# A change to a kernel

A Trainium2 kernel in Tile for eight cores. Each change is traced through the code before it is run; then its result is given, and at the end why.

## The inputs

From the reference program:

~~~python
kernel_name = 'mk_adaln_d1_jaxref_r8_658952'
_drawn_inputs = setup_float32
def setup_float32(seed: int=0):
    np.random.seed(seed)
    _w = jnp.asarray
    def _L0_attn_setup():
        import jax, jax.numpy as jnp
        import numpy as np
        D = 128
        key = jax.random.key(0)
        k0, k1, k2, k3 = jax.random.split(key, 4)
        x = jax.random.normal(k0, (4, 256, D), dtype=jnp.float32)
        Wk = jax.random.normal(k1, (D, D), dtype=jnp.float32) * 0.02
        Wq = jax.random.normal(k2, (D, D), dtype=jnp.float32) * 0.02
        Wv = jax.random.normal(k3, (D, D), dtype=jnp.float32) * 0.02
        return {'x': x, 'Wk': Wk, 'Wq': Wq, 'Wv': Wv}
    _L0_attn_in = _L0_attn_setup()
    def _L0_ffn_setup():
        import jax, jax.numpy as jnp
        import numpy as np
        B, S, H, E, K = (2, 128, 128, 8, 2)
        F = 4 * H
        key = jax.random.key(0)
        ks = jax.random.split(key, 8)
        std = 0.02
        return {'x': jax.random.normal(ks[0], (B, S, H), jnp.float32), 'gate_w': jax.random.normal(ks[1], (E, H), jnp.float32) * (std / np.sqrt(H)), 'gate_bias': jnp.zeros((E,), jnp.float32), 'Wu': jax.random.normal(ks[2], (E, F, H), jnp.float32) * std, 'bu': jnp.zeros((E, F), jnp.float32), 'Wd': jax.random.normal(ks[3], (E, H, F), jnp.float32) * std, 'bd': jnp.zeros((E, H), jnp.float32), 'sWu': jax.random.normal(ks[4], (F, H), jnp.float32) * std, 'sbu': jnp.zeros((F,), jnp.float32), 'sWd': jax.random.normal(ks[5], (H, F), jnp.float32) * std, 'sbd': jnp.zeros((H,), jnp.float32)}
    _L0_ffn_in = _L0_ffn_setup()
    _L0_c = _w((lambda *s: np.random.randn(*s).astype(np.float32) * 0.05)(2, 128))
    _L0_wmod = _w((lambda *s: np.random.randn(*s).astype(np.float32) * 0.05)(128, 6 * 128) * 128 ** (-0.5))
    _d = {'L0_attn_x': _L0_attn_in['x'], 'L0_attn_Wk': _L0_attn_in['Wk'], 'L0_attn_Wq': _L0_attn_in['Wq'], 'L0_attn_Wv': _L0_attn_in['Wv'], 'L0_ffn_gate_w': _L0_ffn_in['gate_w'], 'L0_ffn_gate_bias': _L0_ffn_in['gate_bias'], 'L0_ffn_Wu': _L0_ffn_in['Wu'], 'L0_ffn_bu': _L0_ffn_in['bu'], 'L0_ffn_Wd': _L0_ffn_in['Wd'], 'L0_ffn_bd': _L0_ffn_in['bd'], 'L0_ffn_sWu': _L0_ffn_in['sWu'], 'L0_ffn_sbu': _L0_ffn_in['sbu'], 'L0_ffn_sWd': _L0_ffn_in['sWd'], 'L0_ffn_sbd': _L0_ffn_in['sbd'], 'L0_c': _L0_c, 'L0_wmod': _L0_wmod}
    _x0 = _d['L0_attn_x']
    _d['L0_attn_x'] = jax.random.normal(jax.random.fold_in(jax.random.key(0), 1), (2, 2048, 128), dtype=_x0.dtype)
    del _x0
    return _d
def setup_float32(seed=0):
    import zlib
    import numpy as np
    out = dict(_drawn_inputs(seed))
    spreads = {'L0_ffn_gate_bias': (0.0, 0.352),
     'L0_ffn_bu': (0.0, 0.8),
     'L0_ffn_bd': (0.0, 0.467),
     'L0_ffn_sbu': (0.0, 0.8),
     'L0_ffn_sbd': (0.0, 2.0)}
    factors = {'L0_attn_Wk': 8.0,
     'L0_attn_Wq': 8.0,
     'L0_attn_Wv': 8.0,
     'L0_ffn_gate_w': 5.202,
     'L0_ffn_Wu': 6.016,
     'L0_ffn_Wd': 5.437,
     'L0_ffn_sWu': 8.0,
     'L0_ffn_sWd': 8.0,
     'L0_c': 2.695,
     'L0_wmod': 2.765}
    for name, (base, spread) in spreads.items():
        noise = np.random.default_rng([zlib.crc32(name.encode()), seed]).standard_normal(out[name].shape)
        drawn = base * np.exp(spread * noise) if base else spread * noise
        out[name] = jnp.asarray(drawn.astype(out[name].dtype))
    for name, factor in factors.items():
        out[name] = (out[name] * factor).astype(out[name].dtype)
    return out
def setup_inputs():
    return {k: jnp.asarray(v).astype(jnp.bfloat16) for k, v in setup_float32(0).items()}
~~~

## The kernel

This version passes the check below.

~~~python
import numpy as np
import ml_dtypes
import concourse.bass as bass
from concourse import mybir
from concourse.libnrt import PhysicalAddress, get_dma_mask_from_physical, logical_to_physical_core_id
from contextlib import ExitStack
BF = mybir.dt.bfloat16
F32 = mybir.dt.float32
I32 = mybir.dt.int32
ALU = mybir.AluOpType
ACTF = mybir.ActivationFunctionType
AX = mybir.AxisListType
NEG = -1e30
def input_shard_spec():
    eight = ("core_a", "core_b", "hbm")
    return {
        "L0_attn_x": ("core_a", None, None),
        "L0_c": ("core_a", None),
        "L0_ffn_Wu": (eight, None, None),
        "L0_ffn_Wd": (eight, None, None),
    }
def _mask_table():
    def tok(i):
        return 256 * (i // 2) + 2 * np.arange(128) + (i % 2)
    t = np.zeros((4, 2, 128, 4, 128), np.float32)
    for j in range(4):
        q = tok(j)
        for i in range(4):
            bad = tok(i)[:, None] > q[None, :]
            t[j, 0, :, i, :] = np.where(bad, NEG, 0.0)
            t[j, 1, :, i, :] = np.where(bad.T, NEG, 0.0)
    return t.reshape(4, 2, 128, 512).astype(ml_dtypes.bfloat16)
def kernel(tc, ins, outs):
    nc = tc.nc
    x = ins["L0_attn_x"][0]
    out = outs[0]
    G8 = [list(range(8))]
    masks = nc.inline_tensor(_mask_table(), name="mask_table")
    with ExitStack() as es:
        cp = es.enter_context(tc.tile_pool(name="cp", bufs=1))
        wp = es.enter_context(tc.tile_pool(name="wp", bufs=3))
        psA = es.enter_context(tc.psum_pool(name="psA", bufs=3))
        psB = es.enter_context(tc.psum_pool(name="psB", bufs=3))
        psO = es.enter_context(tc.psum_pool(name="psO", bufs=2))
        ET = mybir.EngineType
        ALL = {ET.PE, ET.Activation, ET.DVE, ET.Pool, ET.SP}
        manual = ExitStack()
        manual.enter_context(tc.manual_schedule(engines=ALL))
        ident = cp.tile([128, 128], BF, name="ident")
        nc.gpsimd.memset(ident[:], 0.0)
        nc.gpsimd.affine_select(
            out=ident[:], in_=ident[:], compare_op=ALU.not_equal, fill=1.0, base=0,
            pattern=[[-1, 128]], channel_multiplier=1,
        )
        epsT = cp.tile([128, 1], F32, name="epsT")
        nc.gpsimd.memset(epsT[:], 1e-5)
        identP = cp.tile([128, 128], BF, name="identP")
        nc.gpsimd.tensor_scalar(identP[:], ident[:], -1.0 / 128.0, None, ALU.add)
        cT = cp.tile([128, 1], BF, name="cT")
        xg = [cp.tile([128, 4, 128], BF, name=f"xg{g}") for g in range(4)]
        wmod = cp.tile([128, 768], BF, name="wmod")
        wqkv = cp.tile([128, 3, 128], BF, name="wqkv")
        def load_x(eng, g):
            eng.dma_start(
                out=xg[g][:].rearrange("p (b u) d -> p b u d", u=2),
                in_=x[512 * g : 512 * (g + 1), :].rearrange("(b p u) d -> p b u d", p=128, u=2),
            )
        nc.scalar.preload_act_table_set("natural_log_exp_and_others")
        nc.scalar.dma_start(out=cT[:], in_=ins["L0_c"].rearrange("o d -> d o"))
        nc.scalar.dma_start(out=wmod[:, 0:256], in_=ins["L0_wmod"][:, 0:256])
        nc.scalar.dma_start(out=wqkv[:, 0], in_=ins["L0_attn_Wq"][:, :])
        pid = nc.sync.partition_id()
        jp = pid % 4
        xqb = cp.tile([128, 4, 128], BF, name="xqb")
        nc.sync.dma_start(
            out=xqb[:],
            in_=x[:, :].rearrange("(s b p u) d -> b u p s d", s=4, b=2, u=2)[bass.ds(jp // 2, 1), bass.ds(jp % 2, 1)].rearrange(
                "b u p s d -> (b u p) s d"
            ),
        )
        nc.sync.dma_start(out=wqkv[:, 1], in_=ins["L0_attn_Wk"][:, :])
        load_x(nc.sync, 0)
        nc.sync.dma_start(out=wmod[:, 256:768], in_=ins["L0_wmod"][:, 256:768])
        load_x(nc.sync, 1)
        mk = cp.tile([128, 512], BF, name="mk")
        nc.sync.dma_start(out=mk[:], in_=masks[bass.ds(jp, 1), 0, :, :].rearrange("o p f -> (o p) f"))
        load_x(nc.sync, 2)
        load_x(nc.sync, 3)
        swun = cp.tile([128, 4, 128], BF, name="swun")
        nc.sync.dma_start(out=swun[:], in_=ins["L0_ffn_sWu"][:, :].rearrange("(n p) d -> p n d", p=128))
        swdn = cp.tile([128, 512], BF, name="swdn")
        nc.sync.dma_start(out=swdn[:], in_=ins["L0_ffn_sWd"][:, :])
        mk7 = cp.tile([128, 7, 512], BF, name="mk7")
        nc.sync.dma_start(out=mk7[:, 3], in_=masks[bass.ds(jp, 1), 1, :, :].rearrange("o p f -> (o p) f"))
        nc.gpsimd.dma_start(out=wqkv[:, 2], in_=ins["L0_attn_Wv"][:, :])
        wun = cp.tile([128, 4, 128], BF, name="wun")
        nc.gpsimd.dma_start(out=wun[:], in_=ins["L0_ffn_Wu"][0].rearrange("(n p) d -> p n d", p=128))
        wdn = cp.tile([128, 512], BF, name="wdn")
        nc.gpsimd.dma_start(out=wdn[:], in_=ins["L0_ffn_Wd"][0])
        misc = cp.tile([44, 128], BF, name="misc")
        nc.gpsimd.dma_start(out=misc[0:32, :], in_=ins["L0_ffn_bu"][:, :].rearrange("e (n p) -> (e n) p", p=128))
        nc.gpsimd.dma_start(out=misc[32:36, :], in_=ins["L0_ffn_sbu"][:].rearrange("(n p) -> n p", p=128))
        nc.gpsimd.dma_start(out=misc[36:44, :], in_=ins["L0_ffn_gate_w"][:, :])
        bd9 = cp.tile([9, 128], BF, name="bd9")
        nc.gpsimd.dma_start(out=bd9[0:8, :], in_=ins["L0_ffn_bd"][:, :])
        nc.gpsimd.dma_start(out=bd9[8:9, :], in_=ins["L0_ffn_sbd"][:].unsqueeze(0))
        gbias = cp.tile([128, 8], BF, name="gbias")
        nc.gpsimd.dma_start(out=gbias[:], in_=ins["L0_ffn_gate_bias"][:].unsqueeze(0).to_broadcast([128, 8]))
        ident32 = cp.tile([128, 128], F32, name="ident32")
        nc.gpsimd.tensor_copy(ident32[:], ident[:])
        wt = cp.tile([128, 4, 9], F32, name="wt")
        nc.gpsimd.memset(wt[:, :, 8:9], 0.1)
        def stats(src, pairs, name):
            t = cp.tile([128, pairs, 6], F32, name=f"st_{name}")
            for b in range(pairs):
                nc.vector.bn_stats(t[:, b], src(b).rearrange("p u d -> p d u"))
            return t
        def rstd(t, pairs, name):
            r = cp.tile([128, pairs, 2], F32, name=f"rs_{name}")
            nc.scalar.activation(r[:], t[:, :, 2::3], ACTF.Ln, scale=1.0 / 128.0, bias=epsT[:])
            nc.scalar.activation(r[:], r[:], ACTF.Exp, scale=-0.5)
            return r
        def normalise(eng, dst, src, st, rs, i):
            b, u = divmod(i, 2)
            eng.tensor_scalar(dst, src, st[:, b, 1 + 3 * u : 2 + 3 * u], rs[:, b, u : u + 1], ALU.subtract, ALU.mult)
        wz = cp.tile([128, 512], BF, name="wz")
        nc.vector.memset(wz[:], 0.0)
        pwarm = [psA.tile([128, 512], F32, name="pwarm", tag="a")]
        def warm(n, w=128):
            for _ in range(n):
                nc.tensor.matmul(pwarm[0][:, 0:w], lhsT=wz[:, 0:128], rhs=wz[:, 0:w], start=True, stop=True)
        xT = [cp.tile([128, 512], BF, name=f"xT{g}") for g in range(4)]
        V = [cp.tile([128, 4, 129], BF, name=f"V{g}") for g in range(4)]
        for g in range(4):
            nc.vector.memset(V[g][:, :, 128:129], 1.0)
        st = [None] * 4
        rs = [None] * 4
        def kstats(g):
            st[g] = stats(lambda b: xg[g][:, 2 * b : 2 * b + 2, :], 2, f"k{g}")
        def tr4(src):
            pz = psB.tile([128, 512], BF, name="pz", tag="b")
            for i in range(4):
                nc.tensor.transpose(pz[:, i * 128 : (i + 1) * 128], src[:, i], ident[:])
            return pz
        def trw(up, dn, pool=psB, tag="b"):
            pt = pool.tile([128, 1024], BF, name="pt", tag=tag)
            for n in range(4):
                nc.tensor.transpose(pt[:, n * 128 : (n + 1) * 128], up[:, n, :], ident[:])
            for n in range(4):
                nc.tensor.transpose(pt[:, 512 + n * 128 : 512 + (n + 1) * 128], dn[:, n * 128 : (n + 1) * 128], ident[:])
            return pt
        ee = cp.tile([128, 3], F32, name="ee")
        warm(7, 512)
        nc.scalar.activation(ee[:, 0:1], cT[:], ACTF.Exp, scale=-1.0)
        nc.vector.tensor_scalar(ee[:, 1:2], ee[:, 0:1], 1.0, None, ALU.add)
        nc.vector.reciprocal(ee[:, 2:3], ee[:, 1:2])
        sc = cp.tile([128, 1], BF, name="sc")
        nc.vector.tensor_tensor(sc[:], ee[:, 2:3], cT[:], ALU.mult)
        sc2 = cp.tile([128, 128], BF, name="sc2")
        nc.vector.tensor_scalar(sc2[:], sc[:].to_broadcast([128, 128]), 2.0, None, ALU.mult)
        pc = psB.tile([128, 8], F32, name="pc", tag="b")
        for n, idx in enumerate((1, 0)):
            nc.tensor.matmul(pc[:, n : n + 1], lhsT=wmod[:, idx * 128 : (idx + 1) * 128], rhs=sc[:], start=True, stop=True)
        mods = cp.tile([128, 4], F32, name="mods")
        nc.vector.tensor_scalar(mods[:, 0:1], pc[:, 0:1], 1.0, None, ALU.add)
        nc.vector.tensor_copy(mods[:, 1:2], pc[:, 1:2])
        stq = stats(lambda b: xqb[:, 2 * b : 2 * b + 2, :], 2, "q")
        warm(3, 512)
        TP = cp.tile([128, 128], BF, name="TP")
        nc.vector.tensor_scalar(TP[:], identP[:], mods[:, 0:1], None, ALU.mult)
        sab = cp.tile([128, 128], BF, name="sab")
        nc.vector.tensor_copy(sab[:], mods[:, 1:2].to_broadcast([128, 128]))
        rsq = rstd(stq, 2, "q")
        pw = psB.tile([128, 512], F32, name="pw", tag="b")
        nc.tensor.matmul(pw[:, 0:128], lhsT=wqkv[:, 0], rhs=TP[:], start=True, stop=True)
        nc.tensor.matmul(pw[:, 128:256], lhsT=wqkv[:, 1], rhs=TP[:], start=True, stop=True)
        nc.tensor.matmul(pw[:, 256:257], lhsT=wqkv[:, 0], rhs=sab[:, 0:1], start=True, stop=True)
        AA = cp.tile([128, 257], BF, name="AA")
        nc.scalar.copy(AA[:], pw[:, 0:257])
        gab = cp.tile([128, 256], F32, name="gab")
        gsg = cp.tile([128, 256], F32, name="gsg")
        ga2 = cp.tile([128, 256], F32, name="ga2")
        pzx0 = psA.tile([128, 512], BF, name="pzx0", tag="a")
        for i in range(4):
            nc.tensor.transpose(pzx0[:, i * 128 : (i + 1) * 128], xg[0][:, i], ident[:])
        pM = psB.tile([128, 132], F32, name="pM", tag="b")
        nc.tensor.matmul(pM[:, 0:128], lhsT=AA[:, 0:128], rhs=AA[:, 128:256], start=True, stop=True)
        nc.tensor.matmul(pM[:, 128:129], lhsT=AA[:, 128:256], rhs=AA[:, 256:257], start=True, stop=True)
        M = cp.tile([128, 128], BF, name="M")
        m0 = cp.tile([128, 1], F32, name="m0")
        zq = cp.tile([128, 4, 128], BF, name="zq")
        for i in range(4):
            r = rsq[:, i // 2, i % 2 : i % 2 + 1]
            nc.vector.tensor_scalar(zq[:, i], xqb[:, i], r, None, ALU.mult)
        nc.scalar.copy(xT[0][:], pzx0[:])
        nc.scalar.mul(M[:], pM[:, 0:128], 1.0 / np.sqrt(128.0))
        nc.scalar.mul(m0[:], pM[:, 128:129], 1.0 / np.sqrt(128.0))
        pzq = []
        for h in range(2):
            pz = psB.tile([128, 256], BF, name="pzq", tag="b")
            for k in range(2):
                nc.tensor.transpose(pz[:, k * 128 : (k + 1) * 128], zq[:, 2 * h + k], ident[:])
            pzq.append(pz)
        ptm = trw(wun, wdn, psO, "o")
        mine = cp.tile([128, 1024], BF, name="mine")
        zqT = cp.tile([128, 512], BF, name="zqT")
        nc.vector.tensor_copy(zqT[:, 0:256], pzq[0][:])
        nc.scalar.copy(zqT[:, 256:512], pzq[1][:])
        kstats(0)
        G = cp.tile([128, 512], BF, name="G")
        pG = [psA.tile([128, 256], F32, name="pG0", tag="a"), psB.tile([128, 256], F32, name="pG1", tag="b")]
        for h in range(2):
            nc.tensor.matmul(pG[h][:], lhsT=M[:], rhs=zqT[:, 256 * h : 256 * (h + 1)], start=True, stop=True)
        nc.vector.tensor_scalar(G[:, 0:256], pG[0][:], m0[:], None, ALU.add)
        nc.scalar.activation(G[:, 256:512], pG[1][:], ACTF.Identity, bias=m0[:])
        pg = psO.tile([128, 264], F32, name="pg", tag="o")
        nc.tensor.matmul(pg[:, 0:128], lhsT=sc2[:], rhs=wmod[:, 256:384], start=True, stop=True)
        nc.tensor.matmul(pg[:, 128:256], lhsT=sc2[:], rhs=wmod[:, 640:768], start=True, stop=True)
        for n, idx in ((256, 3), (257, 4)):
            nc.tensor.matmul(pg[:, n : n + 1], lhsT=wmod[:, idx * 128 : (idx + 1) * 128], rhs=sc[:], start=True, stop=True)
        pwv = psB.tile([128, 256], F32, name="pwv", tag="b")
        nc.tensor.matmul(pwv[:, 0:128], lhsT=TP[:], rhs=wqkv[:, 2], start=True, stop=True)
        nc.tensor.matmul(pwv[:, 128:256], lhsT=sab[:], rhs=wqkv[:, 2], start=True, stop=True)
        warm(1, 512)
        pgs = cp.tile([128, 256], F32, name="pgs")
        nc.vector.tensor_copy(pgs[:], pg[:, 0:256])
        rs[0] = rstd(st[0], 2, "k0")
        mT = cp.tile([128, 44], F32, name="mT")
        nc.vector.scalar_tensor_tensor(ga2[:, 0:128], pgs[:, 0:128], -1.0, pgs[:, 0:128], ALU.mult, ALU.max)
        nc.vector.tensor_scalar(gsg[:, 0:128], pgs[:, 0:128], 0.0, 0.5, ALU.is_ge, ALU.subtract)
        kstats(1)
        nc.vector.scalar_tensor_tensor(gab[:, 0:128], ga2[:, 0:128], 0.5, gsg[:, 0:128], ALU.max, ALU.mult)
        nc.vector.tensor_scalar(mods[:, 3:4], pg[:, 257:258], 1.0, None, ALU.add)
        nc.vector.tensor_copy(mods[:, 2:3], pg[:, 256:257])
        gbB = cp.tile([128, 128], BF, name="gbB")
        WV = cp.tile([128, 128], BF, name="WV")
        nc.vector.tensor_tensor(WV[:], pwv[:, 0:128], gab[:, 0:128], ALU.mult)
        cst = cp.tile([128, 128], F32, name="cst")
        nc.vector.tensor_tensor(cst[:], pwv[:, 128:256], gab[:, 0:128], ALU.mult)
        every = cp.tile([128, 8, 1024], BF, name="every")
        xqc = cp.tile([128, 4, 128], F32, name="xqc")
        def values(g):
            pv_ = psB.tile([128, 4, 128], F32, name="pv_", tag="b")
            for i in range(4):
                nc.tensor.matmul(pv_[:, i], lhsT=xT[g][:, i * 128 : (i + 1) * 128], rhs=WV[:], start=True, stop=True)
            return pv_
        def values_out(g, pv_):
            nc.vector.tensor_tensor(
                V[g][:, :, 0:128], pv_[:], rs[g][:].rearrange("p b u -> p (b u)").unsqueeze(2).to_broadcast([128, 4, 128]), ALU.mult
            )
        poA = psO.tile([128, 3, 129], F32, name="poA", tag="o")
        poB = psO.tile([128, 1, 129], F32, name="poB", tag="o")
        def scores(ps, g, i, W):
            blk = slice(i * 128, (i + 1) * 128)
            if g in (0, 3):
                nc.tensor.matmul(ps[:, 0:128], lhsT=ident[:], rhs=mk[:, blk], start=True, stop=False)
                nc.tensor.matmul(ps[:, 0:128], lhsT=xT[g][:, blk], rhs=G[:, g * 128 : (g + 1) * 128], start=False, stop=True)
                if g == 0:
                    nc.tensor.matmul(ps[:, 128:W], lhsT=xT[g][:, blk], rhs=G[:, 128:512], start=True, stop=True)
            else:
                nc.tensor.matmul(ps[:, 0:W], lhsT=xT[g][:, blk], rhs=G[:, g * 128 : 512], start=True, stop=True)
        def pv(g, i, pT):
            for s in list(range(g + 1, 4)) + [g]:
                po, c = (poA if s < 3 else poB), s % 3
                first = (g, i) == (0, 0) and s in (1, 3)
                last = (g, i, s) in ((2, 3, 2), (3, 3, 3))
                nc.tensor.matmul(
                    po[:, c], lhsT=pT[:, (s - g) * 128 : (s - g + 1) * 128], rhs=V[g][:, i], start=first, stop=last,
                )
        h2T = cp.tile([128, 512], BF, name="h2T")
        h2T32 = cp.tile([128, 512], F32, name="h2T32")
        x2 = cp.tile([128, 4, 128], F32, name="x2")
        lg = cp.tile([128, 4, 8], F32, name="lg")
        rl = cp.tile([128, 4], F32, name="rl")
        bad = cp.tile([128, 4], BF, name="bad")
        good = cp.tile([128, 4], F32, name="good")
        nbad = cp.tile([1, 1], I32, name="nbad")
        onesc = cp.tile([128, 1], BF, name="onesc")
        nc.vector.memset(onesc[:], 1.0)
        def check(po, h):
            sl = slice(3 * h, 3 + h)
            nc.vector.tensor_scalar(good[:, sl], po[:, :, 128], 1e-30, None, ALU.is_ge)
            yield
            nc.vector.scalar_tensor_tensor(good[:, sl], po[:, :, 128], 1e30, good[:, sl], ALU.is_le, ALU.mult)
            yield
        def after(po, h):
            sl = slice(3 * h, 3 + h)
            nc.vector.reciprocal(rl[:, sl], po[:, :, 128])
            yield
            for s in range(3 * h, 3 + h):
                nc.vector.scalar_tensor_tensor(x2[:, s], po[:, s % 3, 0:128], rl[:, s : s + 1], xqc[:, s], ALU.mult, ALU.add)
            sl = slice(2 * h, 2 * h + 2)
            yield
            st2 = stats(lambda b: x2[:, sl, :], 1, f"x2{h}")
            yield
            rs2 = rstd(st2, 1, f"x2{h}")
            if h == 1:
                nc.scalar.preload_act_table_set("gelu_and_others")
            yield
            z2 = cp.tile([128, 2, 128], F32, name=f"zz{h}")
            for k in range(2):
                normalise(nc.vector, z2[:, k], x2[:, 2 * h + k], st2, rs2, k)
                yield
            for k in range(2):
                c = 256 * h + 128 * k
                nc.tensor.transpose(pzz[0][:, c : c + 128], z2[:, k], ident32[:])
            yield
        def h2_bf16():
            nc.scalar.activation(h2T[:], pzz[0][:], ACTF.Identity, scale=mods[:, 3:4], bias=mods[:, 2:3])
        def h2_f32(h):
            c = slice(256 * h, 256 * h + 256)
            nc.vector.tensor_scalar(h2T32[:, c], pzz[0][:, c], mods[:, 3:4], mods[:, 2:3], ALU.mult, ALU.add)
        def gate(h):
            sl = slice(2 * h, 2 * h + 2)
            pl = psB.tile([128, 2, 8], F32, name="pl", tag="b")
            for k in range(2):
                s = 2 * h + k
                nc.tensor.matmul(pl[:, k], lhsT=h2T32[:, 128 * s : 128 * (s + 1)], rhs=mT[:, 36:44], start=True, stop=True)
            nc.vector.tensor_tensor(lg[:, sl], pl[:], gbias[:].unsqueeze(1).to_broadcast([128, 2, 8]), ALU.add)
            for k in range(2):
                nc.vector.max(m8[:, 2 * h + k], lg[:, 2 * h + k])
        m8 = cp.tile([128, 4, 8], F32, name="m8")
        dum = cp.tile([128, 1], F32, name="dum")
        shw = cp.tile([128, 1024], BF, name="shw")
        mk01 = cp.tile([128, 512], BF, name="mk01")
        nc.vector.tensor_scalar(mk01[:], mk[:], -1.0, None, ALU.is_ge)
        full = [cp.tile([128, 8, 128], BF, name=f"full{s}") for s in range(4)]
        units = [(g, i) for g in range(4) for i in range(4)]
        pss = {}
        pts = {}
        def unit_scores(n):
            g, i = units[n]
            pss[n] = psA.tile([128, 512], F32, name="ps", tag="a")
            scores(pss[n], g, i, 128 * (4 - g))
        def unit_exp(n):
            g, i = units[n]
            W = 128 * (4 - g)
            pts[n] = wp.tile([128, 512], BF, name="pT", tag="pT", bufs=8)
            nc.scalar.activation(pts[n][:, 0:W], pss[n][:, 0:W], ACTF.Exp, scale=rs[g][:, i // 2, i % 2 : i % 2 + 1])
            if g in (1, 2):
                (nc.gpsimd if n < 10 else nc.vector).tensor_tensor(pts[n][:, 0:128], pts[n][:, 0:128], mk01[:, i * 128 : (i + 1) * 128], ALU.mult)
        def unit_pv(n):
            pv(*units[n], pts[n])
        def unit(n, *pvs):
            if n < 16:
                unit_scores(n)
                unit_exp(n)
            for m in pvs:
                unit_pv(m)
        def scale_wd(W):
            Wv = W.rearrange("p (n h) -> p n h", h=128)
            nc.gpsimd.tensor_tensor(Wv, Wv, gbB[:].unsqueeze(1).to_broadcast([128, 4, 128]), ALU.mult)
        A = after(poA, 0)
        B = after(poB, 1)
        unit(0)
        pz1 = tr4(xg[1])
        unit(1)
        nc.scalar.copy(mine[:, 0:512], ptm[:, 0:512])
        nc.vector.tensor_copy(xT[1][:], pz1[:])
        unit(2)
        nc.scalar.copy(mine[:, 512:1024], ptm[:, 512:1024])
        gather = ExitStack()
        cc = gather.enter_context(tc.collective(replica_groups=G8, shared_outs=[every[:]], sems=1))
        inc = cc.remote_dma_broadcast_einops(every[:], mine[:], remote_sem=cc.sems[0], repeat="R p f -> S p R f")
        for s in range(4):
            nc.gpsimd.tensor_tensor(xqc[:, s], xqb[:, s], cst[:], ALU.add)
        unit(3)
        rs[1] = rstd(st[1], 2, "k1")
        pv0 = values(0)
        values_out(0, pv0)
        pv1 = values(1)
        unit(4)
        kstats(2)
        values_out(1, pv1)
        pz2_ = tr4(xg[2])
        rs[2] = rstd(st[2], 2, "k2")
        unit(16, 0)
        unit(5, 1, 2)
        nc.vector.tensor_copy(xT[2][:], pz2_[:])
        kstats(3)
        unit(6, 3)
        pv2 = values(2)
        values_out(2, pv2)
        rs[3] = rstd(st[3], 2, "k3")
        unit(7, 4)
        pz3 = tr4(xg[3])
        nc.vector.tensor_copy(xT[3][:], pz3[:])
        unit(8, 5)
        unit(9, 6)
        pm = psB.tile([128, 48], BF, name="pm", tag="b")
        nc.tensor.transpose(pm[:, 0:44], misc[0:44, :], ident[0:44, 0:44])
        nc.vector.tensor_copy(mT[:], pm[:, 0:44])
        pv3 = values(3)
        values_out(3, pv3)
        unit(10, 7)
        unit(11, 8)
        unit(12, 9)
        unit(13, 10, 11)
        CA = check(poA, 0)
        CB = check(poB, 1)
        next(A)
        next(CA)
        next(A)
        next(A)
        unit(14, 12)
        unit(15)
        pts_ = trw(swun, swdn)
        unit(16, 13, 14, 15)
        nc.scalar.copy(shw[:, 0:512], pts_[:, 0:512])
        nc.scalar.mul(shw[:, 512:1024], pts_[:, 512:1024], 0.1)
        next(A)
        next(B)
        next(CB)
        next(B)
        next(CA)
        next(B)
        next(CB)
        next(A)
        next(A)
        nc.vector.tensor_scalar(bad[:], good[:], -1.0, 1.0, ALU.mult, ALU.add)
        pwarm[0] = psA.tile([128, 512], F32, name="pwarm", tag="a")
        warm(8, 512)
        pzz = [psB.tile([128, 512], F32, name="pzz", tag="b")]
        next(A)
        next(B)
        next(B)
        next(B)
        pn = psB.tile([1, 4], F32, name="pn", tag="b")
        nc.tensor.matmul(pn[:], lhsT=onesc[:], rhs=bad[:], start=True, stop=True)
        nc.vector.tensor_reduce(nbad[:], pn[:], AX.X, ALU.max)
        next(B)
        h2_bf16()
        nc.gpsimd.tensor_scalar(gsg[:, 128:256], pgs[:, 128:256], 0.0, 0.5, ALU.is_ge, ALU.subtract)
        nc.gpsimd.tensor_tensor(ga2[:, 128:256], pgs[:, 128:256], gsg[:, 128:256], ALU.mult)
        nc.gpsimd.tensor_scalar(ga2[:, 128:256], ga2[:, 128:256], 0.25, 2.0, ALU.max, ALU.mult)
        nc.gpsimd.tensor_tensor(gbB[:], ga2[:, 128:256], gsg[:, 128:256], ALU.mult)
        nc.gpsimd.tensor_tensor(bd9[:], bd9[:], gbB[0:9, :], ALU.mult)
        scale_wd(shw[:, 512:1024])
        cc.wait_inc(cc.sems[0], inc, acquire=[every[:]])
        gather.close()
        for e in range(8):
            scale_wd(every[:, e, 512:1024])
        for f in full:
            nc.gpsimd.memset(f[:], 0.0)
        manual.close()
        def slow():
            zfT = []
            for g in range(4):
                zf = wp.tile([128, 4, 128], BF, name="zf", tag="zf")
                for i in range(4):
                    normalise(nc.vector, zf[:, i], xg[g][:, i], st[g], rs[g], i)
                pz = tr4(zf)
                t = cp.tile([128, 512], BF, name=f"zfT{g}")
                nc.vector.tensor_copy(t[:], pz[:])
                zfT.append(t)
            nc.gpsimd.memset(mk7[:, 0:3], 0.0)
            nc.gpsimd.memset(mk7[:, 4:7], NEG)
            mk7f = mk7[:].rearrange("p n k -> p (n k)")
            x2f = x2[:].rearrange("p s d -> p (s d)")
            xqf = xqc[:].rearrange("p s d -> p (s d)")
            with tc.For_i(0, 4) as s:
                mx = wp.tile([128, 4], F32, name="mx", tag="mx")
                pss = []
                for g in range(4):
                    ps = (psA if g < 3 else psB).tile([128, 512], F32, name="ps", tag="a" if g < 3 else "b")
                    nc.tensor.matmul(ps[:], lhsT=G[:, bass.ds(s * 128, 128)], rhs=zfT[g][:], start=True, stop=True)
                    sm_ = wp.tile([128, 512], F32, name="sm_", tag="sm_", bufs=4)
                    nc.vector.tensor_tensor(sm_[:], ps[:], mk7f[:, bass.ds((g + 3) * 512 - s * 512, 512)], ALU.add)
                    nc.vector.reduce_max(mx[:, g : g + 1], sm_[:], AX.X)
                    pss.append(sm_)
                negm = wp.tile([128, 1], F32, name="negm", tag="negm")
                nc.vector.tensor_reduce(negm[:], mx[:], AX.X, ALU.max, negate=True)
                po = psO.tile([128, 129], F32, name="po", tag="o")
                for g in range(4):
                    p = wp.tile([128, 512], BF, name="pT", tag="pT", bufs=8)
                    nc.scalar.activation(p[:], pss[g][:], ACTF.Exp, bias=negm[:])
                    pt = psB.tile([128, 512], BF, name="ptt", tag="b")
                    for i in range(4):
                        nc.tensor.transpose(pt[:, i * 128 : (i + 1) * 128], p[:, i * 128 : (i + 1) * 128], ident[:])
                    pT = wp.tile([128, 512], BF, name="pT", tag="pT", bufs=8)
                    nc.vector.tensor_copy(pT[:], pt[:])
                    for i in range(4):
                        nc.tensor.matmul(po[:], lhsT=pT[:, i * 128 : (i + 1) * 128], rhs=V[g][:, i], start=(g == 0 and i == 0), stop=(g == 3 and i == 3))
                r = wp.tile([128, 1], F32, name="r1", tag="r1")
                nc.vector.reciprocal(r[:], po[:, 128:129])
                nc.vector.scalar_tensor_tensor(
                    x2f[:, bass.ds(s * 128, 128)], po[:, 0:128], r[:], xqf[:, bass.ds(s * 128, 128)], ALU.mult, ALU.add
                )
                xs = x2f[:, bass.ds(s * 128, 128)]
                st2 = wp.tile([128, 1, 6], F32, name="sst", tag="sst")
                nc.vector.bn_stats(st2[:, 0], xs.unsqueeze(1).to_broadcast([128, 2, 128]).rearrange("p u d -> p d u"))
                rs2 = rstd(st2, 1, "slow")
                z2 = wp.tile([128, 128], F32, name="sz2", tag="sz2")
                normalise(nc.vector, z2[:], xs, st2, rs2, 0)
                nc.tensor.transpose(pzz[0][:, bass.ds(s * 128, 128)], z2[:], ident32[:])
            h2_bf16()
            nc.scalar.activation(dum[:], h2T[:, 511:512], ACTF.Gelu)
        nb = nc.values_load(nbad[0:1, 0:1], min_val=0, max_val=512, skip_runtime_bounds_check_because="a count of at most 512 queries")
        with tc.If(nb > 0):
            slow()
        manual = ExitStack()
        manual.enter_context(tc.manual_schedule(engines=ALL))
        acc = cp.tile([128, 4, 128], F32, name="acc")
        th = cp.tile([128, 4, 8], F32, name="th")
        sel = cp.tile([128, 4, 8], F32, name="sel")
        sm = cp.tile([128, 4], F32, name="sm")
        wb = cp.tile([128, 4, 9], BF, name="wb")
        wT = cp.tile([9, 512], BF, name="wT")
        def weights():
            nc.vector.tensor_tensor(sel[:], lg[:], m8[:, :, 1:2].to_broadcast([128, 4, 8]), ALU.is_ge)
            nc.vector.scalar_tensor_tensor(th[:], th[:], 1.0, sel[:], ALU.add, ALU.mult)
            nc.vector.tensor_reduce(sm[:], th[:], AX.X, ALU.add)
            nc.vector.tensor_scalar(sm[:], sm[:], 2e-6, None, ALU.add)
            nc.vector.reciprocal(sm[:], sm[:])
            nc.vector.tensor_tensor(wt[:, :, 0:8], th[:], sm[:].unsqueeze(2).to_broadcast([128, 4, 8]), ALU.mult)
            nc.vector.tensor_copy(wb[:], wt[:])
        def W_of(e):
            return shw if e == 8 else every[:, e, :]
        class Piece:
            def __init__(self, e, s0, s1):
                self.e, self.s0, self.s1 = e, s0, s1
            def up(self, k):
                if k == 0:
                    self.a1 = wp.tile([128, 4, 512], BF, name="a1", tag="a1")
                c = slice(128 * self.s0, 128 * self.s1)
                n = 128 * (self.s1 - self.s0)
                pu = psA.tile([128, 512], F32, name="pu", tag="a")
                nc.tensor.matmul(pu[:, 0:n], lhsT=W_of(self.e)[:, k * 128 : (k + 1) * 128], rhs=h2T[:, c], start=True, stop=True)
                nc.scalar.activation(self.a1[:, k, c], pu[:, 0:n], ACTF.Gelu, bias=mT[:, 4 * self.e + k : 4 * self.e + k + 1])
            def down(self, k):
                if k == 0:
                    self.py = psO.tile([128, 4, 128], F32, name="py", tag="o")
                W = W_of(self.e)[:, 512 + k * 128 : 512 + (k + 1) * 128]
                for s in range(self.s0, self.s1):
                    nc.tensor.matmul(
                        self.py[:, s], lhsT=self.a1[:, k, s * 128 : (s + 1) * 128], rhs=W,
                        start=(k == 0 and s == self.s0), stop=(k == 3 and s == self.s1 - 1),
                    )
        def accumulate(p, base, dst=None):
            for s in range(p.s0, p.s1):
                d = acc[:, s] if dst is None else dst(s)
                nc.vector.scalar_tensor_tensor(d, p.py[:, s], wt[:, s, p.e : p.e + 1], base[:, s], ALU.mult, ALU.add)
        def run(pieces, hooks, lag=3):
            q = [(p, k) for p in pieces for k in range(4)]
            for i in range(len(q) + lag):
                if i < len(q):
                    q[i][0].up(q[i][1])
                if i in (2, 4):
                    gate(i // 2 - 1)
                if i >= lag:
                    p, k = q[i - lag]
                    p.down(k)
                    for f in hooks.get((p, k), ()):
                        f()
        full8 = {e: Piece(e, 0, 4) for e in (8, 0, 1, 2, 3, 4, 5, 6)}
        tail = {(e, h): Piece(e, 2 * h, 2 * h + 2) for e in (7,) for h in range(2)}
        res = [cp.tile([128, 128], BF, name=f"res{s}") for s in range(4)]
        def soft():
            nc.scalar.activation(th[:], lg[:], ACTF.Tanh, scale=0.5)
            weights()
        pwt, pbd = [], []
        def wtrans(k):
            if k == 0:
                pwt.append(psB.tile([9, 512], BF, name="pwt", tag="b"))
            nc.tensor.transpose(pwt[0][:, k * 128 : (k + 1) * 128], wb[:, k], ident[:])
            if k == 3:
                nc.vector.tensor_copy(wT[:], pwt[0][:])
        def down_biases(k):
            if k == 0:
                pbd.append(psB.tile([128, 4, 128], F32, name="pbd", tag="b"))
            nc.tensor.matmul(pbd[0][:, k], lhsT=wT[:, k * 128 : (k + 1) * 128], rhs=bd9[:], start=True, stop=True)
            if k == 3:
                nc.vector.tensor_tensor(acc[:], acc[:], pbd[0][:], ALU.add)
        hooks = {(full8[8], 1): [soft]}
        hooks[(full8[8], 3)] = [lambda: nc.vector.tensor_tensor(acc[:], full8[8].py[:], x2[:], ALU.add)]
        hooks[(full8[0], 3)] = [lambda: accumulate(full8[0], acc)]
        hooks[(full8[1], 3)] = [lambda: accumulate(full8[1], acc)]
        for e in range(2, 7):
            hooks[(full8[e], 3)] = [lambda e=e: accumulate(full8[e], acc)]
        for h in range(2):
            hooks[(tail[7, h], 3)] = [
                lambda h=h: accumulate(tail[7, h], acc, lambda s: res[s][:])
            ]
        for k in range(4):
            hooks.setdefault((full8[1], 2), []).append(lambda k=k: wtrans(k))
            hooks.setdefault((full8[3], 2), []).append(lambda k=k: down_biases(k))
        h2_f32(0)
        h2_f32(1)
        run(
            [full8[e] for e in (8, 0, 1, 2, 3, 4, 5, 6)] + [tail[7, 0], tail[7, 1]], hooks
        )
        manual.close()
        with tc.collective(replica_groups=G8, shared_outs=[f[:] for f in full], sems=4) as cc:
            for arm in tc.SwitchCoreId([ET.Pool], n=512):
                rank = arm.logical % 8
                base = arm.logical - rank
                phys = [logical_to_physical_core_id(base + r, arm.node_id_4) for r in range(8)]
                root = PhysicalAddress.from_phys(phys[0], node_id=arm.node_id_4)
                for i in range(4):
                    cc.remote_dma(
                        full[i][:, rank], res[i][:], remote_sem=cc.sems[i], pid=root.pnc, routing_id=root.rid,
                        dma_engine_mask=get_dma_mask_from_physical(phys[rank], phys[0]),
                    )
                if rank == 0:
                    inc = sum(bin(get_dma_mask_from_physical(p, phys[0])).count("1") for p in phys)
                    for i in range(4):
                        cc.wait_inc(cc.sems[i], inc, acquire=[full[i][:]])
        for s in range(4):
            for b in range(2):
                eng = nc.sync if b == 0 else nc.scalar
                eng.dma_start(
                    out=out[b, 512 * s : 512 * (s + 1), :].rearrange("(k p u) d -> p k u d", p=128, u=2),
                    in_=full[s][:, b * 4 : (b + 1) * 4, :].rearrange("p (k u) d -> p k u d", u=2),
                )
~~~

## The check

Each version is built for the chip and then run in the instruction-level simulator with its race detector on. The run must end, and the outputs must be finite and agree with the reference within bounds. A version can fail by a data race, a semaphore race, a deadlock, NaN or inf, wrong values, a read of memory that it has not written, or a refusal by the build. The simulator fills memory that was never written with NaN and refuses most reads of bytes that still belong to an earlier tile. Tile gives a tile its slot at its first write; tiles of one tag take their slots in the order in which the code first writes them, while other ready work may be reordered; a deadlock over slots is found when the kernel is built.

## Change 1, to the kernel above

~~~diff
--- before.py
+++ after.py
@@ -302,14 +302,14 @@
                 normalise(nc.vector, z2[:, k], x2[:, 2 * h + k], st2, rs2, k)
                 yield
             for k in range(2):
-                c = 256 * h + 128 * k
-                nc.tensor.transpose(pzz[0][:, c : c + 128], z2[:, k], ident32[:])
+                nc.tensor.transpose(pzz[h][:, 128 * k : 128 * (k + 1)], z2[:, k], ident32[:])
             yield
         def h2_bf16():
-            nc.scalar.activation(h2T[:], pzz[0][:], ACTF.Identity, scale=mods[:, 3:4], bias=mods[:, 2:3])
+            nc.vector.tensor_scalar(h2T[:, 0:256], pzz[0][:], mods[:, 3:4], mods[:, 2:3], ALU.mult, ALU.add)
+            nc.scalar.activation(h2T[:, 256:512], pzz[1][:], ACTF.Identity, scale=mods[:, 3:4], bias=mods[:, 2:3])
         def h2_f32(h):
             c = slice(256 * h, 256 * h + 256)
-            nc.vector.tensor_scalar(h2T32[:, c], pzz[0][:, c], mods[:, 3:4], mods[:, 2:3], ALU.mult, ALU.add)
+            nc.vector.tensor_scalar(h2T32[:, c], pzz[h][:], mods[:, 3:4], mods[:, 2:3], ALU.mult, ALU.add)
         def gate(h):
             sl = slice(2 * h, 2 * h + 2)
             pl = psB.tile([128, 2, 8], F32, name="pl", tag="b")
@@ -320,8 +320,8 @@
             for k in range(2):
                 nc.vector.max(m8[:, 2 * h + k], lg[:, 2 * h + k])
         m8 = cp.tile([128, 4, 8], F32, name="m8")
+        shw = cp.tile([128, 1024], BF, name="shw")
         dum = cp.tile([128, 1], F32, name="dum")
-        shw = cp.tile([128, 1024], BF, name="shw")
         mk01 = cp.tile([128, 512], BF, name="mk01")
         nc.vector.tensor_scalar(mk01[:], mk[:], -1.0, None, ALU.is_ge)
         full = [cp.tile([128, 8, 128], BF, name=f"full{s}") for s in range(4)]
@@ -416,20 +416,19 @@
         next(B)
         next(CB)
         next(A)
+        nc.vector.tensor_scalar(bad[:], good[:], -1.0, 1.0, ALU.mult, ALU.add)
         next(A)
-        nc.vector.tensor_scalar(bad[:], good[:], -1.0, 1.0, ALU.mult, ALU.add)
         pwarm[0] = psA.tile([128, 512], F32, name="pwarm", tag="a")
         warm(8, 512)
-        pzz = [psB.tile([128, 512], F32, name="pzz", tag="b")]
+        pn = psB.tile([1, 4], F32, name="pn", tag="b")
+        nc.tensor.matmul(pn[:], lhsT=onesc[:], rhs=bad[:], start=True, stop=True)
+        pzz = [psB.tile([128, 256], F32, name=f"pzz{h}", tag="b") for h in range(2)]
         next(A)
+        next(B)
+        nc.vector.tensor_reduce(nbad[:], pn[:], AX.X, ALU.max)
         next(B)
         next(B)
         next(B)
-        pn = psB.tile([1, 4], F32, name="pn", tag="b")
-        nc.tensor.matmul(pn[:], lhsT=onesc[:], rhs=bad[:], start=True, stop=True)
-        nc.vector.tensor_reduce(nbad[:], pn[:], AX.X, ALU.max)
-        next(B)
-        h2_bf16()
         nc.gpsimd.tensor_scalar(gsg[:, 128:256], pgs[:, 128:256], 0.0, 0.5, ALU.is_ge, ALU.subtract)
         nc.gpsimd.tensor_tensor(ga2[:, 128:256], pgs[:, 128:256], gsg[:, 128:256], ALU.mult)
         nc.gpsimd.tensor_scalar(ga2[:, 128:256], ga2[:, 128:256], 0.25, 2.0, ALU.max, ALU.mult)
@@ -458,11 +457,12 @@
             mk7f = mk7[:].rearrange("p n k -> p (n k)")
             x2f = x2[:].rearrange("p s d -> p (s d)")
             xqf = xqc[:].rearrange("p s d -> p (s d)")
+            z2f = cp.tile([128, 512], F32, name="z2f")
             with tc.For_i(0, 4) as s:
                 mx = wp.tile([128, 4], F32, name="mx", tag="mx")
                 pss = []
                 for g in range(4):
-                    ps = (psA if g < 3 else psB).tile([128, 512], F32, name="ps", tag="a" if g < 3 else "b")
+                    ps = psA.tile([128, 512], F32, name="ps", tag="a")
                     nc.tensor.matmul(ps[:], lhsT=G[:, bass.ds(s * 128, 128)], rhs=zfT[g][:], start=True, stop=True)
                     sm_ = wp.tile([128, 512], F32, name="sm_", tag="sm_", bufs=4)
                     nc.vector.tensor_tensor(sm_[:], ps[:], mk7f[:, bass.ds((g + 3) * 512 - s * 512, 512)], ALU.add)
@@ -471,10 +471,10 @@
                 negm = wp.tile([128, 1], F32, name="negm", tag="negm")
                 nc.vector.tensor_reduce(negm[:], mx[:], AX.X, ALU.max, negate=True)
                 po = psO.tile([128, 129], F32, name="po", tag="o")
+                pt = psB.tile([128, 512], BF, name="ptt", tag="b")
                 for g in range(4):
                     p = wp.tile([128, 512], BF, name="pT", tag="pT", bufs=8)
                     nc.scalar.activation(p[:], pss[g][:], ACTF.Exp, bias=negm[:])
-                    pt = psB.tile([128, 512], BF, name="ptt", tag="b")
                     for i in range(4):
                         nc.tensor.transpose(pt[:, i * 128 : (i + 1) * 128], p[:, i * 128 : (i + 1) * 128], ident[:])
                     pT = wp.tile([128, 512], BF, name="pT", tag="pT", bufs=8)
@@ -490,11 +490,10 @@
                 st2 = wp.tile([128, 1, 6], F32, name="sst", tag="sst")
                 nc.vector.bn_stats(st2[:, 0], xs.unsqueeze(1).to_broadcast([128, 2, 128]).rearrange("p u d -> p d u"))
                 rs2 = rstd(st2, 1, "slow")
-                z2 = wp.tile([128, 128], F32, name="sz2", tag="sz2")
-                normalise(nc.vector, z2[:], xs, st2, rs2, 0)
-                nc.tensor.transpose(pzz[0][:, bass.ds(s * 128, 128)], z2[:], ident32[:])
-            h2_bf16()
-            nc.scalar.activation(dum[:], h2T[:, 511:512], ACTF.Gelu)
+                normalise(nc.vector, z2f[:, bass.ds(s * 128, 128)], xs, st2, rs2, 0)
+            for s in range(4):
+                nc.tensor.transpose(pzz[s // 2][:, 128 * (s % 2) : 128 * (s % 2 + 1)], z2f[:, 128 * s : 128 * (s + 1)], ident32[:])
+            nc.scalar.activation(dum[:], pzz[1][:, 255:256], ACTF.Gelu)
         nb = nc.values_load(nbad[0:1, 0:1], min_val=0, max_val=512, skip_runtime_bounds_check_because="a count of at most 512 queries")
         with tc.If(nb > 0):
             slow()
@@ -584,6 +583,7 @@
         for k in range(4):
             hooks.setdefault((full8[1], 2), []).append(lambda k=k: wtrans(k))
             hooks.setdefault((full8[3], 2), []).append(lambda k=k: down_biases(k))
+        h2_bf16()
         h2_f32(0)
         h2_f32(1)
         run(
~~~

### Trace

1. The diff, hunk by hunk.
 - `after`: the transposes go to `pzz[h][:, 128 * k : ...]` in place of one `pzz[0]` with columns `c`.
 - `h2_bf16`: columns 0:256 on the Vector engine from `pzz[0]`, 256:512 on the Scalar engine from `pzz[1]`. `h2_f32(h)` reads `pzz[h]`.
 - `shw` and `dum` swap creation order in `cp`.
 - `bad` moves one `next(A)` earlier. `pn` and its matmul move before `pzz`. `pzz` becomes two tiles of [128, 256] F32, pool `psB`, tag "b". `nbad` is reduced after the next `next(B)`. `h2_bf16()` leaves this place.
 - `slow`: new `z2f` [128, 512] F32; all four `ps` tiles in `psA`; one `ptt` per trip; transposes after the loop; `dum` reads `pzz[1]`; the inner `h2_bf16()` goes.
 - `h2_bf16()` is called before `h2_f32(0)`, after the `If`.

2. Generator positions. `after` yields after the reciprocal (1), `x2` (2), stats (3), rstd (4), normalise k=0 (5), normalise k=1 (6) and the transposes (7). A: three nexts before `unit(14, 12)`, the fourth after the `shw` copies, the fifth before `bad`, the sixth after it, the seventh after `pzz` exists. B: three nexts before `bad`; then 4, then the reduce, then 5, 6, 7. Position 7 of B fills `pzz[1]` before `manual.close()`. Both generators reach all their bodies, and `pzz` is bound before either reads it.

3. Is `good` complete at the moved `bad`? `check` needs two nexts each for CA and CB. The second `next(CA)` and second `next(CB)` both precede the fifth `next(A)`. Slice `slice(0, 3)` and slice `slice(3, 4)` cover the four columns. `bad` depends on nothing in position 6 of A, so the move is free of data effects.

4. Column arithmetic. h=0: k=0 gives 0:128, k=1 gives 128:256 of `pzz[0]`. h=1 gives the same columns of `pzz[1]`. Old c = 256, 384 for h=1 correspond to h2T 256:512, which the Scalar engine now fills from all 256 columns of `pzz[1]`. `h2T32[:, c]` has 256 columns and so does `pzz[h][:]`. Widths match, and every column read was written.

5. Slots of `psB` tag "b", three of them. First writes run ..., `pm`, `pv3`, `pts_`, `pn`, `pzz0`, `pzz1`. Does any wait for a later reader? `pm` ends at the `mT` copy, `pv3` at `values_out(3, pv3)`, `pts_` at `nc.scalar.mul(shw[:, 512:1024], ...)`; all three precede `pn` in the code. The three new tiles therefore find slots whose readers were issued earlier. Next claimants are the gate's `pl` tiles at i=2 and i=4 of `run`: `pn` was released by the `nbad` reduce, and `pzz0`/`pzz1` after `h2_bf16`, `h2_f32(0)`, `h2_f32(1)`, all issued before `run`. `pwt` and `pbd` come later. No slot cycle on the main path. Banks: 3 + 3 + 2 = 8, unchanged, as each tile pads to one bank.

6. Engine order for a cycle under manual scheduling. TensorE: the eight warm matmuls, `pn` (waits `bad`), transposes A7 (wait normalise of A), transposes B7. Vector: `bad`, A6, the reduce (waits `pn`), B5 (waits rstd from B4), B6. Scalar: rstd of B4 with its table preload. `pn` waits only on `bad`, which precedes the reduce on the Vector queue. B4 issues Scalar work only, from `st2` made at B3. The graph runs forward.

7. `slow`, slots. Inside the `If`, `pzz0` and `pzz1` stay live because `h2_bf16` reads them afterwards, leaving one "b" slot. `tr4(zf)` for g=0..3: each `pz` is released by the copy into `zfT`, so one slot serves. In the loop the four `ps` now use `psA`'s three slots: `ps` of g=3 takes the slot of g=0, whose last reader is the `sm_` add, issued before it. `pss` holds `sm_`, with `bufs=4`, so nothing later reads an old `ps`. The old `ps` on `psB` for g=3 would have taken the lone slot along with `ptt`; it moved. `ptt` is now the only "b" tile of a trip.

8. One `ptt` for four g: for g=1 the transposes overwrite columns that `nc.vector.tensor_copy(pT[:], pt[:])` of g=0 reads. These are two accesses of one tile, so Tile's dependence tracking orders write after read. Each g rewrites all 512 columns before its copy. `pT`/`p` counts are unchanged. Closed.

9. `z2f`: trip s=0 writes 0:128, s=1 128:256, s=3 384:512. After the loop `pzz[s // 2]` at 128·(s % 2) takes columns 128s: s=0 to `pzz[0]` 0:128, s=2 to `pzz[1]` 0:128, s=3 to `pzz[1]` 128:256. All are written before the read, and the loop's back edge is a full barrier by default. The tile's first write lies inside the loop and its reader outside; its tag is its own in `cp`, so no other tile competes for the slot. The printed lines give no conflict, though how the builder treats that placement is not visible. Space grows by 2048 bytes less the removed `sz2` (3 × 512).

10. Is `dum` right? It reads `pzz[1][:, 255:256]`, written by the s=3 transpose. It applies Gelu at the end of `slow`, after the loop's Ln and Exp, so the Gelu set is active again, as on the untaken path by `preload_act_table_set("gelu_and_others")`. `h2_bf16`'s Identity follows; the Trainium skill on ScalarE activation says cheap functions such as identity sit in every set.

11. Does removing the earlier `h2_bf16()` leave a reader of `h2T` unserved? Readers are `up` matmuls in `run`, after the new call. The old `dum` read of `h2T` is gone too. If the branch is not taken, `pzz` holds the values of steps A7 and B7; if taken, the rewritten values. Either way both `h2T` and `h2T32` draw from the same tiles after the `If`. Fed by two engines, `h2T`'s halves are disjoint, and the matmul over 0:512 waits for both through Tile.

12. Bank collisions. The Trainium skill's PSUM page counts even two reads of one bank by ScalarE and VectorE as a collision. `h2_bf16` on the Vector engine reads `pzz[0]`; the Scalar part reads `pzz[1]`, a different bank. Then `h2_f32(1)` on the Vector engine reads `pzz[1]` close behind the Scalar read. Is that ordered? Tile serializes any same-bank pair of two engines within a tensor, so a semaphore stands between them. In `slow`, `dum`'s Scalar read of `pzz[1]` is ordered likewise against the later Vector read.

13. Operands. The new Vector instruction has one PSUM input, F32, and two [128, 1] scalars from `mods`, both F32, with bf16 output in SBUF: legal. `mods[:, 2:4]` were written long before from `pg`. The fp32 transposes go to F32 PSUM. Two transposes in one bank clear only bits, not data, so the first keeps its columns. `pn` is read by the Vector engine as before, with `nbad` written before `values_load`.

14. The `shw`/`dum` swap changes only creation order in `cp`; neither is shared by tag.

15. Weighing. No fault was found. The riskiest new access is the Vector read of `pzz[1]` in `h2_f32(1)` just behind the Scalar read in `h2_bf16`; both name the same tile, so Tile orders them. Next is three tiles on three "b" slots, closed by `nc.vector.tensor_reduce(nbad[:], pn[:], AX.X, ALU.max)`, which frees one before the branch. A small doubt remains over `z2f` first being written inside the loop. The forecast is a pass.

Verdict before the run: it passes the check (chance of passing: 87 in 100).

### Result

The version passed the check.

## Why change 1 passed

A near version deadlocked:

~~~text
concourse.bass_interp.DeadlockException: Deadlock detected!
Tile ptt_691 (needed by I-653, BassTileLoopBlock from kernel.py::461) is waiting for a slot of tag 'b' of pool 'psB' (bufs=3); only 2 of that tag's slots are held (by pzz0_560, pzz1_561), but this control-flow block can't start until as many are free as its body uses.
If the tiles on a line above must be live at the same time, raise bufs= for their tag or give some of them another tag.
Core 0, ins I-750, InstMatmult from kernel.py::495 deadlocked waiting for instruction I-749, InstTensorScalarPtr from kernel.py::125 to complete in instruction I-750
[cut]
~~~

From that version to this one:

~~~diff
--- before.py
+++ after.py
@@ -472,8 +472,8 @@
                 nc.vector.tensor_reduce(negm[:], mx[:], AX.X, ALU.max, negate=True)
                 po = psO.tile([128, 129], F32, name="po", tag="o")
+                pt = psB.tile([128, 512], BF, name="ptt", tag="b")
                 for g in range(4):
                     p = wp.tile([128, 512], BF, name="pT", tag="pT", bufs=8)
                     nc.scalar.activation(p[:], pss[g][:], ACTF.Exp, bias=negm[:])
-                    pt = psB.tile([128, 512], BF, name="ptt", tag="b")
                     for i in range(4):
                         nc.tensor.transpose(pt[:, i * 128 : (i + 1) * 128], p[:, i * 128 : (i + 1) * 128], ident[:])
~~~

The tight place is pool `psB`, tag "b", with three slots. `pzz` is now two tiles, and both stay held across `slow()` because `h2_bf16()` and `h2_f32` read them after the `If`. One slot is therefore left for `with tc.For_i(0, 4) as s:`.

The rule, as the message puts it for this block: it can't start until as many slots of the tag are free as its body uses. In the near version `ptt` was created inside `for g in range(4):`, four tiles per trip. The message names `ptt_691`, needed by the loop block I-653, with two slots held by `pzz0_560` and `pzz1_561`. One free slot was refused, so the body counted for more than one. The stuck pair I-749 and I-750 is likely the consequence: `normalise` in the loop that never starts, and the transpose of `z2f` behind it.

Here `pt = psB.tile(` stands before the inner loop, so a trip has one "b" tile, filled once for each of the four `g`, and one slot suffices. Tile orders each rewrite behind the copy into `pT`. The `ps` of g=3 is in `psA`, so it claims none.

In the starting kernel, a single `pzz` left two slots, and its body, with four `ptt` tiles and one `ps` on "b", fitted. How the builder counts is not printed.

On a chip. No chip run of this version is shown, and a pass in the simulator leaves that open.

The trace in hindsight. Step 7 decided it: two slots held by `pzz0` and `pzz1`, one left, and `ptt` the only "b" tile of a trip. That count recounts correctly, but the step lacked the rule that the whole loop block waits for its slots before starting; its reasoning of slots released in turn would have cleared the near version's four `ptt` tiles as well. Step 15 ranked the read of `pzz[1]` in `h2_f32(1)` above the slots. The result settles step 9's doubt about `z2f` being first written inside the loop, as far as the build goes; whether the simulator ever entered the `If` is not shown.

To carry over. When a change makes more tiles live across a Tile loop whose body does not use them, subtract them from the tag's `bufs` and check that the slots left cover what the loop body uses as a block. A tile created inside an unrolled inner loop can raise that need even if its instances die one after another.
